# A change to a kernel

A Trainium2 kernel in raw Bass. Each change is traced through the code before it is run; then its result is given, and at the end why.

## The inputs

From the reference program:

~~~python
kernel_name = 'mk_conv_seq_d1_conv_nhwc96_fe286c'
_drawn_inputs = setup_inputs
def setup_inputs(seed: int = 0):
    np.random.seed(seed)
    _w = jnp.asarray
    def _rec_inputs():
        import jax
        import jax.numpy as jnp
        _gk = jax.random.key(seed)
        x = -9.26e-05 + 0.9999 * jax.random.normal(jax.random.fold_in(_gk, 1), (8, 512, 96, 96), jnp.float32)
        return x
    x = _rec_inputs()
    def _L0_conv_setup():
        import jax, jax.numpy as jnp
        import numpy as np
        B, C, H, W = (8, 512, 96, 96)
        CQ = C // 8
        NEG = jnp.float32(1e+30)
        ks = jax.random.split(jax.random.key(seed), 8)
        s = 0.05
        return {'x': jax.random.normal(ks[0], (B, C, H, W), jnp.float32), 'Wq': jax.random.normal(ks[1], (CQ, C), jnp.float32) * s, 'bq': jnp.zeros((CQ,), jnp.float32), 'Wk': jax.random.normal(ks[2], (CQ, C), jnp.float32) * s, 'bk': jnp.zeros((CQ,), jnp.float32), 'Wv': jax.random.normal(ks[3], (C, C), jnp.float32) * s, 'bv': jnp.zeros((C,), jnp.float32), 'gamma': jnp.full((1,), 0.1, jnp.float32)}
    _L0_conv_all = _L0_conv_setup()
    _L0_conv_in = {k: v for k, v in _L0_conv_all.items() if k in ('Wq', 'bq', 'Wk', 'bk', 'Wv', 'bv', 'gamma', )}
    del _L0_conv_all
    return {
        "x": x,
        "L0_conv_Wq": _L0_conv_in["Wq"],
        "L0_conv_bq": _L0_conv_in["bq"],
        "L0_conv_Wk": _L0_conv_in["Wk"],
        "L0_conv_bk": _L0_conv_in["bk"],
        "L0_conv_Wv": _L0_conv_in["Wv"],
        "L0_conv_bv": _L0_conv_in["bv"],
        "L0_conv_gamma": _L0_conv_in["gamma"],
    }
def setup_inputs(seed=0):
    import zlib
    import numpy as np
    out = dict(_drawn_inputs(seed))
    spreads = {'L0_conv_bq': (0.0, 0.321), 'L0_conv_bk': (0.0, 0.8), 'L0_conv_bv': (0.0, 0.8)}
    factors = {}
    for name, (base, spread) in spreads.items():
        noise = np.random.default_rng([zlib.crc32(name.encode()), seed]).standard_normal(out[name].shape)
        drawn = base * np.exp(spread * noise) if base else spread * noise
        out[name] = jnp.asarray(drawn.astype(out[name].dtype))
    for name, factor in factors.items():
        out[name] = (out[name] * factor).astype(out[name].dtype)
    return out
~~~

## The kernel

This version passes the check below. Parts that the changes do not touch are left out, as marked.

~~~python
from contextlib import ExitStack
import concourse.bass as bass
from concourse import mybir
ALU = mybir.AluOpType
ACT = mybir.ActivationFunctionType
AX_X = mybir.AxisListType.X
AX_XY = mybir.AxisListType.XY
F32 = mybir.dt.float32
F32R = mybir.dt.float32r
P = 128
N = 96
POS = N * N
ROWS = 4
CP = ROWS * N
CHUNKS = N // ROWS
ERING = 4
# ... lines 17 to 21 left out
V_HI_GROUPS, V_LO_GROUPS = (4, 6, 8, 10), (5, 7, 9, 11)
XRING = 6
CBANKS = 4
RBANKS = 3
BLOCK = 32
BLOCKS = N // BLOCK
COPIES = P // BLOCK
# ... lines 29 to 34 stand in the diff
    first = (n - B_FIRST) * B_EACH
    return list(range(first, min(first + B_EACH, CHUNKS))) if B_FIRST <= n <= B_LAST else []
def out_slot(n):
    return n % (CHUNKS - 1)
def criss_cross_attention(nc, x, x_col, x_row, wqk_t, wv_t, bqk, bv, gamma, out):
    B = x.shape[0]
    C = wv_t.shape[0]
    CT = C // P
    CQ = wqk_t.shape[1] // 2
    assert x.shape[1] == CHUNKS and x.shape[2] == P and x.shape[3] == CT * CP and 2 * CQ == P
    HALVES = 2
    halves = [slice(h * CT // HALVES, (h + 1) * CT // HALVES) for h in range(HALVES)]
    SLOT = CT * CP
    e_dram = nc.dram_tensor("e_scratch", (2, B, CHUNKS, BLOCKS, N, ROWS * BLOCK), F32, kind="Internal").ap()
    ctx = ExitStack()
    with ctx:
        def sb(name, shape, dt=F32, at=None):
            return (at or ctx).enter_context(nc.sbuf_tensor(name, shape, dt))
        def sem(name):
            return ctx.enter_context(nc.semaphore(name))
        with ExitStack() as s1:
            XA = sb("XA", [P, 2, CT, CP], F32, s1)
            Sx = sb("Sx", [P, 2, CT, CP], F32R, s1)
            E = sb("E", [P, ERING, CP], F32, s1)
            KQ = sb("KQ", [P, POS], F32, s1)
            Kg = sb("Kg", [P, 2, CP], F32, s1)
            st = sb("st", [P, 4, N], F32, s1)
            mx_c = sb("mx_c", [P, N], F32, s1)
            zs_c = sb("zs_c", [P, N], F32, s1)
# ... lines 64 to 68 left out
        Y = sb("Y", [P, CHUNKS + 1, CT, CP])
# ... lines 70 to 80 left out
        with ExitStack() as s5:
            sb("below_split", [P, CP], F32, s5)
            q_split = sb("q_split", [P, CP], F32R, s5)
        Q = sb("Q", [P, 2, CP])
        k_split = sb("k_split", [P, 2, CP], F32R)
# ... lines 86 to 93 left out
        bank = [ctx.enter_context(nc.psum_tensor(f"bank{i}", [P, 512], F32)) for i in range(8)]
        oc_ps, or_ps, proj_ps = (*bank[0:3], bank[5]), (bank[7], *bank[0:2]), bank[3:5]
        er_halves = (bank[6], bank[2])
# ... lines 97 to 102 left out
        def split_halves(a):
            return halves if a else [halves[0], slice(CT // HALVES, CT - 1)]
# ... lines 105 to 110 left out
        def mx(along):
            return mx_r[:, :] if along else mx_c[0:N, :]
        def zs(along):
            return zs_r[:, :] if along else zs_c[0:N, :]
        def weights(i):
# ... lines 116 to 118 left out
            return Pe[:, j, :] if j < PRING else Q[:, 0, :]
        def keys(i):
            return slice(0, N) if p_buffer(i) % 2 else slice(BLOCK, P)
        def no_keys(i):
            return slice(N, P) if p_buffer(i) % 2 else slice(0, BLOCK)
        def by_row(at):
            return at.rearrange("p (b r f) -> p r b f", b=BLOCKS, r=ROWS)
        def by_block(at):
            return at.rearrange("p (b r f) -> p b r f", b=BLOCKS, r=ROWS)
        def per_block(at):
            return at.rearrange("k (p q) -> k q p", q=BLOCKS).unsqueeze(2).to_broadcast((N, BLOCKS, COPIES, BLOCK))
        wqk_in, wv_in, small_in = sem("wqk_in"), sem("wv_in"), sem("small_in")
        w_hi_made, w_lo_made, gbv_made = sem("w_hi_made"), sem("w_lo_made"), sem("gbv_made")
        ident_made, zeros_made = sem("ident_made"), sem("zeros_made")
        kg_zeroed, k_zeroed = sem("kg_zeroed"), sem("k_zeroed")
        xa_in = [sem(f"xa_in{j}") for j in range(2)]
        xa_first_in = [sem(f"xa_first_in{j}") for j in range(4)]
        x_hi_made, x_lo_made, x_half_used = sem("x_hi_made"), sem("x_lo_made"), sem("x_half_used")
        qk_summed, kq_evicted = sem("qk_summed"), sem("kq_evicted")
        q_gathered, k_gathered = sem("q_gathered"), sem("k_gathered")
        kq_low_made, k_copied, e_added = sem("kq_low_made"), sem("k_copied"), sem("e_added")
        e_summed, e_maxed, e_shifted = sem("e_summed"), sem("e_maxed"), sem("e_shifted")
        e_exped, c_masked, z_summed = sem("e_exped"), sem("c_masked"), sem("z_summed")
        e_stored = [sem(f"e_stored{j}") for j in range(ERING)]
        st_turned, st_step, st_exped = sem("st_turned"), sem("st_step"), sem("st_exped")
# ... lines 144 to 149 stand in the diff
        c_moved_dve, c_moved_act, r_added = sem("c_moved_dve"), sem("c_moved_act"), sem("r_added")
        y_hi_made, y_lo_made, y_half_used = sem("y_hi_made"), sem("y_lo_made"), sem("y_half_used")
        proj_summed, out_made = sem("proj_summed"), sem("out_made")
        xres_in = [sem(f"xres_in{j}") for j in range(2)]
        out_stored, last_stored = [sem(f"out_stored{j}") for j in range(2)], sem("last_stored")
        by_dma = (*xa_in, *xa_first_in, *e_stored, *p_in, *xt_in, *xres_in, *out_stored, last_stored)
        by_pe = (x_half_used, qk_summed, e_summed, o_summed, y_half_used, proj_summed)
        by_act = (x_hi_made, kq_evicted, k_copied, q_gathered, e_exped, c_moved_act, y_hi_made)
        by_dve = (x_lo_made, e_added, e_maxed, e_shifted, z_summed, p_turned, c_moved_dve, r_added, y_lo_made, out_made, f_made)
        by_pool = (kq_low_made, k_gathered, c_masked, p_scaled)
        START = {**{s: 16 for s in by_dma}, **{s: 8 for s in (*by_pe, *by_act, *by_dve, *by_pool)}}
        def past(s, n):
            return n + START[s]
        def e_no(a, i):
            return a * (2 * CHUNKS) + i + 1
        def shift_no(a, i):
# ... lines 166 to 171 stand in the diff
            return i % PRING if i >= CHUNKS else i % PRING_C
        def p_loads(b, i):
            if p_buffer(i) == PRING:
                return b * (CHUNKS // PRING_C) + i // PRING_C + 1
            each = CHUNKS // PRING_C + CHUNKS // PRING
            return b * each + (CHUNKS // PRING_C + (i - CHUNKS) // PRING if i >= CHUNKS else i // PRING_C) + 1
# ... lines 178 to 187 left out
        def e_landed(eng, a, i):
            eng.wait_ge(e_stored[i % ERING], past(e_stored[i % ERING], 16 * (a * (2 * CHUNKS // ERING) + i // ERING + 1)))
        def batches(eng, prologue, whole, last):
# ... lines 191 to 193 left out
            last(B - 1)
        block = ctx.enter_context(nc.Block())
        @block.sync
        def _(sp):
            for s in by_dma:
                sp.sem_inc(s, START[s])
            def load_xa(a, m):
                if m >= 2:
                    sp.wait_ge(x_lo_made, past(x_lo_made, (a * CHUNKS + m - 1) * HALVES))
                else:
                    out_landed(sp, a - 1, m)
                sp.dma_start(XA[:, m % 2, :, :].rearrange("p t n -> p (t n)"), x[a, m, :, :]).then_inc(xa_in[m % 2], 16)
            def load_xa_first(m):
                if m >= 4:
                    sp.wait_ge(x_lo_made, past(x_lo_made, (m - 3) * HALVES))
                    sp.wait_ge(qk_summed, past(qk_summed, m - 3))
                sp.dma_start(xa(0, m).rearrange("p t n -> p (t n)"), x[0, m, :, :]).then_inc(xa_first_in[m % 4], 16)
            def store_row_energies(a, m):
                sp.wait_ge(e_exped, past(e_exped, e_no(a, m)))
                sp.dma_start(e_dram[1, a, m, :, :, :].rearrange("b i x -> i b x"),
# ... lines 214 to 220 stand in the diff
            def load_p(b, i):
                along, n = i // CHUNKS, i % CHUNKS
                if i == PRING:
                    sp.wait_ge(e_summed, past(e_summed, e_no(b, 2 * CHUNKS - 1)))
                else:
                    back = PRING_C if PRING < i < CHUNKS + PRING else PRING
                    sp.wait_ge(p_turned, past(p_turned, p_no(b, i - back)))
                e_landed(sp, b, n if along else CHUNKS + n)
                sp.dma_start(weights(i)[keys(i), :], e_dram[along, b, n, :, :, :].rearrange("b (p q) x -> (b p) (q x)", q=BLOCKS))\
                    .then_inc(p_in[p_buffer(i)], 16)
            def load_xt(b, along, i):
                p = x_piece(b, along, i)
                if p >= XRING:
                    sp.wait_ge(o_summed, past(o_summed, (p - XRING + 1) * PIECE))
                x_turned = x_row if along else x_col
                sp.dma_start(XT[keys(along * CHUNKS + i * PIECE // ROWS), p % XRING, :, :], x_turned[b, i, :, :, :])\
                    .then_inc(xt_in[p % XRING], 16)
            def load_xres(b, n):
                if n in (0, CHUNKS - 1):
                    sp.wait_ge(x_lo_made, past(x_lo_made, min(b + (1 if n == 0 else 2), B) * CHUNKS * HALVES))
                    out_landed(sp, b - 1 if n == 0 else b, CHUNKS - 1 if n == 0 else 0)
                else:
                    sp.wait_ge(y_lo_made, past(y_lo_made, (b * CHUNKS + n) * HALVES))
                sp.dma_start(Y[:, out_slot(n), :, :].rearrange("p t n -> p (t n)"), x[b, n, :, :])\
                    .then_inc(xres_in[n % 2], 16)
            def store_out(b, n):
                sp.wait_ge(out_made, past(out_made, (b * CHUNKS + n + 1) * CT))
                sp.dma_start(out[b, n, :, :], Y[:, out_slot(n), :, :].rearrange("p t n -> p (t n)"))\
                    .then_inc(out_stored[n % 2], 16)
            def store_last(b, c):
                n = CHUNKS - 1
                sp.wait_ge(out_made, past(out_made, (b * CHUNKS + n) * CT + c + 1))
                sp.dma_start(out[b, n, :, c * CP:(c + 1) * CP], Y[:, out_slot(n), c, :]).then_inc(last_stored, 16)
# ... lines 254 to 312 left out
            def prologue():
                sp.dma_start(raw_qk[:, :, :], wqk_t.rearrange("(t p) n -> p t n", p=P)).then_inc(wqk_in, 16)
                load_xa_first(0)
                sp.dma_start(bqk_sb[:, :], bqk).then_inc(small_in, 16)
                sp.dma_start(gamma_sb[:, :], gamma.to_broadcast((P, 1))).then_inc(small_in, 16)
                sp.dma_start(bv_sb[:, :], bv).then_inc(small_in, 16)
                for m in range(1, 4):
                    load_xa_first(m)
                for m in range(CHUNKS):
                    if m + 4 == CHUNKS:
                        sp.dma_start(raw_v[:, :, :], wv_t.rearrange("(t p) n -> p t n", p=P)).then_inc(wv_in, 16)
                        sp.wait_ge(zeros_made, 3)
# ... lines 325 to 339 left out
            def last(b):
                column_stage(b)
                row_stage(b, False)
            batches(sp, prologue, whole, last)
            for n in range(CHUNKS - 3, CHUNKS):
                out_landed(sp, B - 1, n)
        @block.gpsimd
        def _(pool):
            for s in by_pool:
                pool.sem_inc(s, START[s])
            def gather_k(a, g):
                if g == 0:
                    pool.wait_ge(kq_evicted, past(kq_evicted, (a + 1) * CHUNKS))
                    pool.wait_ge(kg_zeroed, a + 1)
                pool.wait_ge(e_summed, past(e_summed, e_no(a, CHUNKS + g - 2)))
                src = KQ[0:CQ, :].rearrange("p (h w) -> p w h", w=N)[:, g * ROWS:(g + 1) * ROWS, :]
                nc.gpsimd.tensor_copy(Kg[0:CQ, g % 2, :].rearrange("p (w h) -> p w h", w=ROWS), src)\
                    .then_inc(k_gathered, 1)
            def zero_kg(a, before=True):
                if before:
                    out_landed(pool, a - 1, KG_SLOT)
# ... lines 361 to 370 stand in the diff
                along, n = i // CHUNKS, i % CHUNKS
                if n == 0:
                    pool.wait_ge(f_made, past(f_made, b * 2 + along + 1))
                pool.wait_ge(p_in[p_buffer(i)], past(p_in[p_buffer(i)], 16 * p_loads(b, i)))
                f = F[:, along, :, n * ROWS:(n + 1) * ROWS].unsqueeze(3).to_broadcast((P, BLOCKS, ROWS, BLOCK))
                at = by_block(weights(i))
                nc.gpsimd.tensor_tensor(at, at, f, ALU.mult).then_inc(p_scaled, 1)
            def column_stage(b):
                for i in range(PRING):
                    scale(b, i)
# ... lines 381 to 387 stand in the diff
                pool.wait_ge(p_scaled, past(p_scaled, p_no(a - 1, last_scaled)))
                if m:
                    pool.wait_ge(kq_low_made, past(kq_low_made, split_no(a, m - 1) * 2))
                pool.wait_ge(kq_evicted, past(kq_evicted, a * CHUNKS + m + 1))
                at = slice(m * CP, (m + 1) * CP)
                nc.gpsimd.tensor_tensor(q_split[CQ:P, :], KQ[CQ:P, at], k_split[CQ:P, 0, :].bitcast(F32), ALU.subtract)\
                    .then_inc(kq_low_made, 1)
# ... lines 395 to 400 stand in the diff
                    a_now = a_chunks(n) if more else []
                    b_now = b_groups(n) if more else []
                    if a_now:
                        low_kq(b + 1, a_now[0], CHUNKS + n + 3)
# ... lines 405 to 416 stand in the diff
                        zero_kg(b + 1)
                    if a_now:
                        if n < A_LAST:
# ... lines 420 to 428 stand in the diff
                nc.gpsimd.affine_select(out=ident[:, :], in_=ident[:, :], compare_op=ALU.not_equal, fill=1.0,
                                        base=0, pattern=[[-1, N]], channel_multiplier=1).then_inc(ident_made, 1)
                pool.wait_ge(ident_made, 2)
                nc.gpsimd.memset(Q[CQ:P, :, :], 0.0).then_inc(zeros_made, 1)
                pool.wait_ge(zeros_made, 1)
                nc.gpsimd.memset(Pe[:, :, :], 0.0).then_inc(zeros_made, 1)
# ... lines 435 to 438 left out
                gather_k(0, 0)
                gather_k(0, 1)
                for g in range(CHUNKS):
                    if g + 2 < CHUNKS:
                        gather_k(0, g + 2)
                    mask(0, g)
# ... lines 445 to 447 left out
            def last(b):
                column_stage(b)
                row_stage(b, False)
            batches(pool, prologue, whole, last)
        @block.scalar
        def _(act):
            for s in by_act:
                act.sem_inc(s, START[s])
            def round_x(a, m, hs=range(HALVES)):
# ... lines 457 to 463 left out
                for h in hs:
# ... lines 465 to 469 left out
                    nc.scalar.activation(sx(a, m)[:, 0, cts, :], xa(a, m)[:, cts, :], ACT.Copy).then_inc(x_hi_made, 1)
            def evict_kq(a, m, before=True):
                ps = qk_ps(a, m)
                act.wait_ge(qk_summed, past(qk_summed, a * CHUNKS + m + 1))
                act.wait_ge(e_summed, past(e_summed, e_no(a, m - 2)))
                if m % 4 == 0 and before:
                    out_landed(act, a - 1, KQ_SLOT + m // 4)
                nc.scalar.activation(KQ[:, m * CP:(m + 1) * CP], ps[:, 0:CP], ACT.Identity, bias=bqk_sb[:, :])
                nc.scalar.activation(Q[0:CQ, m % 2, :], ps[CQ:P, 0:CP], ACT.Identity, bias=bqk_sb[CQ:P, :])\
                    .then_inc(kq_evicted, 1)
            def keep_kq(a, m):
# ... lines 481 to 483 left out
                nc.scalar.activation(KQ[:, m * CP:(m + 1) * CP], qk_ps(a, m)[:, 0:CP], ACT.Identity, bias=bqk_sb[:, :])
            def round_kq(a, m):
                ps = qk_ps(a, m)
                act.wait_ge(e_summed, past(e_summed, e_no(a, m - 1)))
                if m == 0:
                    act.wait_ge(p_turned, past(p_turned, p_no(a - 1, CHUNKS - 1)))
                nc.scalar.activation(k_split[:, 0, :], ps[:, 0:CP], ACT.Identity, bias=bqk_sb[:, :])
                nc.scalar.activation(q_split[0:CQ, :], ps[CQ:P, 0:CP], ACT.Identity, bias=bqk_sb[CQ:P, :])\
                    .then_inc(kq_evicted, 1)
            def copy_k(a, m):
                act.wait_ge(kq_low_made, past(kq_low_made, split_no(a, m) * 2 - 1))
                nc.scalar.activation(k_split[CQ:P, 0, :], KQ[0:CQ, m * CP:(m + 1) * CP], ACT.Copy).then_inc(k_copied, 1)
            def round_v(ct):
# ... lines 497 to 505 stand in the diff
                    at, row = slice(m * ROWS + r, m * ROWS + r + 1), by_row(E[0:N, m % ERING, :])[:, r, :, :]
                    last = nc.scalar.activation(row, row, ACT.Exp, bias=mx_r[:, at], accum_out=zs_r[:, at])
                last.then_inc(e_exped, 1)
            def gather_q(a, g):
# ... lines 510 to 518 stand in the diff
                nc.scalar.activation(to, oc_ps[i % CBANKS][:, 0:CT * N].rearrange("p (t n r) -> p t n r", t=CT, r=ROWS),
                                     ACT.Copy).then_inc(c_moved_act, 1)
            def round_y(b, n, hs=range(HALVES)):
                act.wait_ge(r_added, past(r_added, b * N + (n + 1) * ROWS))
                if n == 0:
                    act.wait_ge(o_summed, past(o_summed, o_no(b, N - 1)))
                for h in hs:
# ... lines 526 to 530 left out
                    nc.scalar.activation(Sy[:, 0, cts, :], Y[:, n + 1, cts, :], ACT.Copy).then_inc(y_hi_made, 1)
            def choose_factors(a):
                act.wait_ge(e_summed, past(e_summed, e_no(a, 2 * CHUNKS - 1)))
                nc.scalar.activation(Kg[0:N, 0, :].rearrange("k (q b p) -> k q b p", q=BLOCKS, b=COPIES),
                                     per_block(ident[:, :]), ACT.Copy).then_inc(f_chooser, 1)
            def factors(a):
                act.wait_ge(st_step, a * 7 + 3)
                nc.scalar.activation(st[0:N, 1:3, :], st[0:N, 1:3, :], ACT.Exp).then_inc(st_exped, 1)
            def column_stage(b):
                for j in range(2):
                    out_landed(act, b - 1, CHUNKS - 3 + j)
                act.wait_ge(y_lo_made, past(y_lo_made, b * CHUNKS * HALVES))
                for i in range(ERING):
                    e_landed(act, b, 2 * CHUNKS - ERING + i)
                act.wait_ge(f_made, past(f_made, b * 2 + 2))
                for g in range(CHUNKS):
                    move_column(b, g * ROWS + 1)
                    move_column(b, g * ROWS + 3)
                    if b == 0 and g in V_HI_GROUPS:
                        round_v(V_HI_GROUPS.index(g))
            def row_stage(b, more):
                round_y(b, 0)
                for n in range(CHUNKS):
# ... lines 554 to 567 left out
                            round_x(b + 1, a_now[1] + 1, (1,))
                        round_kq(b + 1, a_now[1])
                    if more and n + 1 == A_FIRST:
                        round_x(b + 1, 0)
                    unattended = n + 1 < CHUNKS <= n + 2
                    for g in b_now[:3]:
                        if g + 2 < CHUNKS:
# ... lines 575 to 580 stand in the diff
                    elif n + 1 < CHUNKS:
                        round_y(b, n + 1)
                    if a_now:
                        copy_k(b + 1, a_now[1])
                        if n == A_LAST:
                            gather_q(b + 1, 0)
                        row_exponentials(b + 1, a_now[0])
                        if n == A_LAST:
                            gather_q(b + 1, 1)
                            row_exponentials(b + 1, a_now[1])
# ... lines 591 to 596 stand in the diff
                    factors(b + 1)
            def prologue():
                act.wait_ge(wqk_in, 16)
                nc.scalar.activation(Wqk_hi[:, :, :], raw_qk[:, :, :], ACT.Copy).then_inc(w_hi_made, 1)
                round_x(0, 0)
                round_x(0, 1)
                act.wait_ge(small_in, 48)
                act.wait_ge(zeros_made, 1)
                nc.scalar.activation(k_split[CQ:P, 1, :], Q[CQ:P, 1, :], ACT.Copy).then_inc(k_zeroed, 1)
# ... lines 606 to 624 left out
            def last(b):
                column_stage(b)
                row_stage(b, False)
            batches(act, prologue, whole, last)
        @block.vector
        def _(dve):
            for s in by_dve:
                dve.sem_inc(s, START[s])
            def low_x(a, m, hs=range(HALVES)):
                for h in hs:
                    cts = split_halves(a)[h]
                    dve.wait_ge(x_hi_made, past(x_hi_made, (a * CHUNKS + m) * HALVES + h + 1))
                    nc.vector.tensor_tensor(sx(a, m)[:, 1, cts, :], xa(a, m)[:, cts, :],
                                            sx(a, m)[:, 0, cts, :].bitcast(F32), ALU.subtract).then_inc(x_lo_made, 1)
            def low_y(b, n, h):
                dve.wait_ge(y_hi_made, past(y_hi_made, (b * CHUNKS + n) * HALVES + h + 1))
                nc.vector.tensor_tensor(Sy[:, 1, halves[h], :], Y[:, n + 1, halves[h], :],
                                        Sy[:, 0, halves[h], :].bitcast(F32), ALU.subtract).then_inc(y_lo_made, 1)
            def low_v(ct):
# ... lines 644 to 650 stand in the diff
                m = mx(along)[:, n * ROWS:(n + 1) * ROWS]
                dve.wait_ge(e_summed, past(e_summed, e_no(a, i)))
                if i == CHUNKS and before:
                    out_landed(dve, a - 1, KG_SLOT)
                nc.vector.tensor_reduce(m, ps, AX_X, ALU.max, negate=True).then_inc(e_maxed, 1)
                if i == 0 and before:
                    out_landed(dve, a - 1, E_SLOT)
                e_landed(dve, a, i - ERING)
                dve.wait_ge(e_maxed, past(e_maxed, e_no(a, i)))
                nc.vector.tensor_tensor(by_row(E[0:N, i % ERING, :]), ps.rearrange("p r (b f) -> p r b f", b=BLOCKS),
                                        m.unsqueeze(2).unsqueeze(3).to_broadcast((N, ROWS, BLOCKS, BLOCK)),
                                        ALU.add).then_inc(e_shifted, 1)
            def add_energies(a, m):
                dve.wait_ge(e_summed, past(e_summed, e_no(a, m)))
                if m == 0:
                    out_landed(dve, a - 1, E_SLOT)
                e_landed(dve, a, m - ERING)
                to = by_row(E[0:N, m % ERING, :])
                for k, ps in enumerate(er_halves):
                    parts = ps[0:N, 0:2 * HALVES * N].rearrange("p (r h n) -> p r n h", r=2, h=HALVES)
                    nc.vector.tensor_reduce(to[:, 2 * k:2 * k + 2, :, :], parts, AX_X, ALU.add)\
                        .then_inc(e_added, 1)
                dve.wait_ge(e_added, past(e_added, split_no(a, m) * 2))
# ... lines 674 to 679 stand in the diff
                else:
                    dve.wait_ge(c_masked, past(c_masked, a * CHUNKS + n + 1))
                nc.vector.tensor_reduce(zs(along)[:, n * ROWS:(n + 1) * ROWS], by_row(E[0:N, i % ERING, :]), AX_XY, ALU.add)\
                    .then_inc(z_summed, 1)
            def factors(a, before=True):
                dve.wait_ge(st_turned, a + 1)
                dve.wait_ge(e_maxed, past(e_maxed, e_no(a, 2 * CHUNKS - 1)))
                if before:
                    out_landed(dve, a - 1, KG_SLOT)
                nc.vector.tensor_tensor(st[0:N, 0, :], st_ps[:, 0, :], mx(0), ALU.min).then_inc(st_step, 1)
                dve.wait_ge(st_step, a * 7 + 1)
                nc.vector.tensor_tensor(st[0:N, 1, :], st[0:N, 0, :], mx(0), ALU.subtract).then_inc(st_step, 1)
                nc.vector.tensor_tensor(st[0:N, 2, :], st[0:N, 0, :], st_ps[:, 0, :], ALU.subtract).then_inc(st_step, 1)
            def factors_of_columns(a):
# ... lines 694 to 700 stand in the diff
                nc.vector.tensor_scalar(st[0:N, 1:3, :], st[0:N, 1:3, :], gamma_sb[0:N, 0:1], None, ALU.mult)
                dve.wait_ge(st_step, steps + 6)
                nc.vector.reciprocal(st[0:N, 3, :], st[0:N, 0, :]).then_inc(st_step, 1)
                dve.wait_ge(st_step, steps + 7)
                nc.vector.tensor_tensor(st[0:N, 1, :], st[0:N, 1, :], st[0:N, 3, :], ALU.mult).then_inc(f_ready, 1)
            def factors_of_rows(a):
# ... lines 707 to 709 left out
            def take_factors(a, along):
                dve.wait_ge(f_turned, a * 2 + along + 1)
                dve.wait_ge(p_scaled, past(p_scaled, p_no(a, -1)))
                nc.vector.tensor_copy(F[:, along, :, :], f_ps[along].rearrange("p (q n) -> p q n", q=BLOCKS))\
                    .then_inc(f_made, 1)
            def turn(b, i):
                dve.wait_ge(p_scaled, past(p_scaled, p_no(b, i)))
                dve.wait_ge(o_summed, past(o_summed, o_no(b, (i - 2) * ROWS + ROWS - 1)))
                nc.vector.transpose(Pt[:, i % 2, :].rearrange("j (r p q) -> j q r p", r=ROWS, q=BLOCKS),
                                    by_block(weights(i))).then_inc(p_turned, 1)
            def move_column(b, i):
                dve.wait_ge(o_summed, past(o_summed, o_no(b, i)))
                to = Y[:, 1:, :, :].rearrange("p n t (r w) -> p t n r w", w=N)[:, :, :, :, i]
                nc.vector.tensor_copy(to, oc_ps[i % CBANKS][:, 0:CT * N].rearrange("p (t n r) -> p t n r", t=CT, r=ROWS))\
                    .then_inc(c_moved_dve, 1)
            def add_row(b, n, r):
                i = n * ROWS + r
                dve.wait_ge(o_summed, past(o_summed, o_no(b, N + i)))
                at = Y[:, n + 1, :, r * N:(r + 1) * N]
                nc.vector.tensor_tensor(at, or_ps[i % RBANKS][:, 0:CT * N].rearrange("p (t n) -> p t n", t=CT), at,
                                        ALU.add).then_inc(r_added, 1)
            def finish(b, n, c):
# ... lines 732 to 735 left out
                at = Y[:, out_slot(n), c, :]
                nc.vector.scalar_tensor_tensor(at, proj_ps[c % 2][:, 0:CP], bv_sb[:, c:c + 1], at,
                                               op0=ALU.add, op1=ALU.add).then_inc(out_made, 1)
            def column_stage(b):
# ... lines 740 to 742 left out
                for i in range(ERING):
                    e_landed(dve, b, 2 * CHUNKS - ERING + i)
                for g in range(CHUNKS):
                    turn(b, g + 1)
                    move_column(b, g * ROWS)
                    move_column(b, g * ROWS + 2)
                    if b == 0 and g in V_LO_GROUPS:
                        low_v(V_LO_GROUPS.index(g))
            def row_stage(b, more):
# ... lines 752 to 754 left out
                for r in range(ROWS):
# ... lines 756 to 830 left out
            def prologue():
                dve.wait_ge(w_hi_made, 1)
                nc.vector.tensor_tensor(Wqk_lo[:, :, :], raw_qk[:, :, :], Wqk_hi[:, :, :].bitcast(F32),
                                        ALU.subtract).then_inc(w_lo_made, 1)
# ... lines 835 to 860 left out
            def last(b):
                column_stage(b)
                row_stage(b, False)
            batches(dve, prologue, whole, last)
        @block.tensor
        def _(pe):
            for s in by_pe:
                pe.sem_inc(s, START[s])
            def project_kq(a, m):
                ps = qk_ps(a, m)
# ... lines 871 to 873 left out
                for ct in range(CT):
                    if ct % (CT // HALVES) == 0:
                        pe.wait_ge(x_lo_made, past(x_lo_made, (a * CHUNKS + m) * HALVES + ct // (CT // HALVES) + 1))
                    if a == 0 and ct == CT - 1:
                        last = nc.tensor.matmul(ps[:, 0:CP], raw_qk[:, ct, :], xa(a, m)[:, ct, :], start=False, stop=True)
                        continue
                    for n, (w, lo) in enumerate(((Wqk_hi, 0), (Wqk_hi, 1), (Wqk_lo, 0))):
                        last = nc.tensor.matmul(ps[:, 0:CP], w[:, ct, :], sx(a, m)[:, lo, ct, :],
                                                start=(ct == 0 and n == 0), stop=(ct == CT - 1 and n == 2))
                    if ct == CT // HALVES - 1:
                        last.then_inc(x_half_used, 1)
                last.then_inc(qk_summed, 1)
            def row_energies(m):
                pe.wait_ge(kq_evicted, past(kq_evicted, m + 1))
                pe.wait_ge(e_shifted, past(e_shifted, shift_no(0, m - turns(0))))
                for r in range(ROWS):
                    last = nc.tensor.matmul(er_ps(0, m)[0:N, r * N:(r + 1) * N], Q[:, m % 2, r * N:(r + 1) * N],
                                            KQ[:, m * CP + r * N:m * CP + (r + 1) * N], start=True, stop=True)
                last.then_inc(e_summed, 1)
            def split_row_energies(a, m):
# ... lines 894 to 898 left out
                for r in range(ROWS):
                    at, to = slice(r * N, (r + 1) * N), slice(r % 2 * HALVES * N, (r % 2 + 1) * HALVES * N)
                    last = nc.tensor.matmul(er_halves[r // 2][0:N, to].rearrange("p (h n) -> p h n", h=HALVES),
                                            q_split[:, at], k_split[:, :, at], start=True, stop=True)
                last.then_inc(e_summed, 1)
            def column_energies(a, g):
                pe.wait_ge(q_gathered, past(q_gathered, a * CHUNKS + g + 1))
                pe.wait_ge(k_gathered, past(k_gathered, a * CHUNKS + g + 1))
                if a and g < 2:
# ... lines 908 to 915 stand in the diff
                last.then_inc(e_summed, 1)
            def turn_stats(a):
                if a == 0:
                    pe.wait_ge(z_summed, past(z_summed, shift_no(a, CHUNKS - 1)))
                else:
                    pe.wait_ge(e_exped, past(e_exped, e_no(a, CHUNKS - 1)))
# ... lines 922 to 924 left out
            def turn_factors(a, along):
# ... lines 926 to 928 left out
                for q in range(BLOCKS):
                    last = nc.tensor.matmul(f_ps[along][:, q * N:(q + 1) * N], Kg[0:N, along, q * P:(q + 1) * P],
                                            ident[:, :] if along else st[0:N, 1, :], start=True, stop=True)
                last.then_inc(f_turned, 1)
            def attend_column(b, g, r):
                i = g * ROWS + r
                j, u = i // PIECE, i % PIECE
                if r == 0:
                    pe.wait_ge(p_turned, past(p_turned, p_no(b, g)))
# ... lines 938 to 942 left out
                for ct in range(CT):
                    last = nc.tensor.matmul(oc_ps[i % CBANKS][:, ct * N:(ct + 1) * N],
                                            XT[:, j % XRING, u, ct * P:(ct + 1) * P], Pt[:, g % 2, r * N:(r + 1) * N],
                                            start=True, stop=True)
                last.then_inc(o_summed, 1)
            def attend_row(b, n, r):
                i = n * ROWS + r
                j, u = i // PIECE, i % PIECE
                if r == 0:
                    pe.wait_ge(p_turned, past(p_turned, p_no(b, CHUNKS + n)))
# ... lines 953 to 962 left out
                for ct in range(CT):
                    last = nc.tensor.matmul(or_ps[i % RBANKS][:, ct * N:(ct + 1) * N],
                                            XT[:, j % XRING, u, ct * P:(ct + 1) * P],
                                            Pt[:, n % 2, r * N:(r + 1) * N], start=True, stop=True)
                last.then_inc(o_summed, 1)
            def project(b, n, c):
                pe.wait_ge(out_made, past(out_made, (b * CHUNKS + n) * CT + c - 1))
                at = slice(c * P, (c + 1) * P)
                for ct in range(CT):
                    if c == 0 and ct % (CT // HALVES) == 0:
                        pe.wait_ge(y_lo_made, past(y_lo_made, (b * CHUNKS + n) * HALVES + ct // (CT // HALVES) + 1))
                    for k, (w, lo) in enumerate(((Wv_hi, 0), (Wv_hi, 1), (Wv_lo, 0))):
                        last = nc.tensor.matmul(proj_ps[c % 2][:, 0:CP], w[:, ct, at], Sy[:, lo, ct, :],
                                                start=(ct == 0 and k == 0), stop=(ct == CT - 1 and k == 2))
                    if c == CT - 1 and ct == CT // HALVES - 1:
                        last.then_inc(y_half_used, 1)
                last.then_inc(proj_summed, 1)
            def column_stage(b):
                pe.wait_ge(r_added, past(r_added, b * N))
                for g in range(CHUNKS):
                    for r in range(ROWS):
                        attend_column(b, g, r)
            def row_stage(b, more):
                for n in range(2):
                    for r in range(ROWS):
# ... lines 988 to 1047 left out
            def last(b):
                column_stage(b)
                row_stage(b, False)
            batches(pe, prologue, whole, last)
# ... lines 1052 to 1076 left out
~~~

## The check

Each version is built for the chip and then run in the instruction-level simulator with its race detector on. The run must end, and the outputs must be finite and agree with the reference within bounds. A version can fail by a data race, a semaphore race, a deadlock, NaN or inf, wrong values, a read of memory that it has not written, or a refusal by the build. The simulator fills memory that was never written with NaN and refuses most reads of bytes that still belong to an earlier tile.

## Change 1, to the kernel above

~~~diff
--- before.py
+++ after.py
@@ -29,6 +29,7 @@
 A_FIRST, A_LAST = 6, 17
 B_FIRST, B_LAST = 18, 22
 B_EACH = 5
+C_SPLIT = range(1, 20, 2)
 def a_chunks(n):
     return [2 * (n - A_FIRST), 2 * (n - A_FIRST) + 1] if A_FIRST <= n <= A_LAST else []
 def b_groups(n):
@@ -144,6 +145,7 @@
         f_chooser, f_ready, f_turned, f_made = sem("f_chooser"), sem("f_ready"), sem("f_turned"), sem("f_made")
         p_in = [sem(f"p_in{j}") for j in range(PRING_C)]
         q_zeroed = sem("q_zeroed")
+        c_low_made, c_copied, c_half_added = sem("c_low_made"), sem("c_copied"), sem("c_half_added")
         p_scaled, p_turned = sem("p_scaled"), sem("p_turned")
         xt_in = [sem(f"xt_in{j}") for j in range(XRING)]
         o_summed = sem("o_summed")
@@ -166,6 +168,14 @@
             return i + 1 if a == 0 else (a + 1) * CHUNKS + i - CHUNKS + 1
         def split_no(a, m):
             return (a - 1) * CHUNKS + m + 1
+        def splits(a, g):
+            return a > 0 and g in C_SPLIT
+        def c_split_no(a, g):
+            return (a - 1) * len(C_SPLIT) + C_SPLIT.index(g) + 1
+        def of_columns(at, g):
+            return at.rearrange("p (h w) -> p w h", w=N)[:, g * ROWS:(g + 1) * ROWS, :]
+        def column_by_column(at):
+            return at.rearrange("p (w h) -> p w h", w=ROWS)
         def p_no(b, i):
             return b * (2 * CHUNKS) + i + 1
         def p_buffer(i):
@@ -214,7 +224,10 @@
                              E[0:N, m % ERING, :].rearrange("p (b x) -> p b x", b=BLOCKS))\
                     .then_inc(e_stored[m % ERING], 16)
             def store_column_energies(a, g):
-                sp.wait_ge(c_masked, past(c_masked, a * CHUNKS + g + 1))
+                if splits(a, g):
+                    sp.wait_ge(e_exped, past(e_exped, e_no(a, CHUNKS + g)))
+                else:
+                    sp.wait_ge(c_masked, past(c_masked, a * CHUNKS + g + 1))
                 sp.dma_start(e_dram[0, a, g, :, :, :].rearrange("b i x -> i b x"),
                              E[0:N, g % ERING, :].rearrange("p (b x) -> p b x", b=BLOCKS))\
                     .then_inc(e_stored[g % ERING], 16)
@@ -361,10 +374,26 @@
                     pool.wait_ge(p_scaled, past(p_scaled, p_no(a - 1, CHUNKS + B_FIRST + 3)))
                 nc.gpsimd.memset(Kg[CQ:P, :, :], 0.0).then_inc(kg_zeroed, 1)
                 pool.wait_ge(kg_zeroed, a + 1)
+            def low_columns(a, g, last_scaled):
+                pool.wait_ge(p_scaled, past(p_scaled, p_no(a - 1, last_scaled)))
+                pool.wait_ge(k_gathered, past(k_gathered, a * CHUNKS + g))
+                pool.wait_ge(c_masked, past(c_masked, a * CHUNKS + g - 1))
+                pool.wait_ge(q_gathered, past(q_gathered, a * CHUNKS + g + 1))
+                nc.gpsimd.tensor_tensor(column_by_column(q_split[CQ:P, :]), of_columns(KQ[CQ:P, :], g),
+                                        column_by_column(k_split[CQ:P, 0, :].bitcast(F32)), ALU.subtract)\
+                    .then_inc(c_low_made, 1)
+                pool.wait_ge(c_low_made, c_split_no(a, g))
+                nc.gpsimd.tensor_tensor(column_by_column(k_split[0:CQ, 1, :]), of_columns(KQ[0:CQ, :], g),
+                                        column_by_column(k_split[0:CQ, 0, :].bitcast(F32)), ALU.subtract)\
+                    .then_inc(k_gathered, 1)
             def mask(a, g):
-                pool.wait_ge(e_exped, past(e_exped, e_no(a, CHUNKS + g)))
+                if splits(a, g):
+                    pool.wait_ge(e_maxed, past(e_maxed, e_no(a, CHUNKS + g)))
+                else:
+                    pool.wait_ge(e_exped, past(e_exped, e_no(a, CHUNKS + g)))
                 at = by_block(E[0:N, g % ERING, :])
-                nc.gpsimd.affine_select(out=at, in_=at, compare_op=ALU.not_equal, fill=0.0, base=0,
+                nc.gpsimd.affine_select(out=at, in_=at, compare_op=ALU.not_equal,
+                                        fill=-1.0e30 if splits(a, g) else 0.0, base=0,
                                         pattern=[[-BLOCK, BLOCKS], [0, ROWS], [-1, BLOCK]], channel_multiplier=1)\
                     .then_inc(c_masked, 1)
             def scale(b, i):
@@ -381,7 +410,8 @@
                 for g in range(CHUNKS):
                     scale(b, g + PRING)
             def zero_q(a):
-                pool.wait_ge(e_summed, past(e_summed, e_no(a, CHUNKS - 1)))
+                pool.wait_ge(e_summed, past(e_summed, e_no(a, CHUNKS + C_SPLIT[-1])))
+                pool.wait_ge(c_masked, past(c_masked, a * CHUNKS + C_SPLIT[-1]))
                 nc.gpsimd.memset(Q[CQ:P, 1, :], 0.0).then_inc(q_zeroed, 1)
                 pool.wait_ge(q_zeroed, a)
             def low_kq(a, m, last_scaled):
@@ -395,6 +425,16 @@
                 pool.wait_ge(kq_low_made, past(kq_low_made, split_no(a, m) * 2 - 1))
                 nc.gpsimd.tensor_tensor(k_split[0:CQ, 1, :], KQ[0:CQ, at], k_split[0:CQ, 0, :].bitcast(F32), ALU.subtract)\
                     .then_inc(kq_low_made, 1)
+            def keys_of(a, g, last_scaled):
+                if g + 2 in C_SPLIT:
+                    mask(a, g)
+                    low_columns(a, g + 2, last_scaled)
+                else:
+                    if g == C_SPLIT[-1]:
+                        zero_q(a)
+                    if g + 2 < CHUNKS:
+                        gather_k(a, g + 2)
+                    mask(a, g)
             def row_stage(b, more):
                 scale(b, CHUNKS + 3)
                 for n in range(CHUNKS):
@@ -405,12 +445,9 @@
                     if b_now and b_now[0] == 0:
                         pool.wait_ge(y_lo_made, past(y_lo_made, (b * CHUNKS + n + 1) * HALVES))
                         gather_k(b + 1, 0)
-                        gather_k(b + 1, 1)
-                        zero_q(b + 1)
+                        low_columns(b + 1, 1, CHUNKS + n + 3)
                     for g in b_now[:3]:
-                        if g + 2 < CHUNKS:
-                            gather_k(b + 1, g + 2)
-                        mask(b + 1, g)
+                        keys_of(b + 1, g, CHUNKS + n + 3)
                     if n + 4 < CHUNKS:
                         scale(b, CHUNKS + n + 4)
                     if more and n == A_LAST:
@@ -420,9 +457,7 @@
                             pool.wait_ge(y_lo_made, past(y_lo_made, (b * CHUNKS + n + 2) * HALVES))
                         low_kq(b + 1, a_now[1], CHUNKS + n + 4)
                     for g in b_now[3:]:
-                        if g + 2 < CHUNKS:
-                            gather_k(b + 1, g + 2)
-                        mask(b + 1, g)
+                        keys_of(b + 1, g, min(CHUNKS + n + 4, 2 * CHUNKS - 1))
             def prologue():
                 nc.gpsimd.memset(ident[:, :], 0.0).then_inc(ident_made, 1)
                 pool.wait_ge(ident_made, 1)
@@ -497,9 +532,17 @@
                 act.wait_ge(wv_in, 16)
                 nc.scalar.activation(Wv_hi[:, ct, :], raw_v[:, ct, :], ACT.Copy).then_inc(w_hi_made, 1)
             def exponentials(a, i):
-                act.wait_ge(e_shifted, past(e_shifted, shift_no(a, i)))
-                at = E[0:N, i % ERING, :]
-                nc.scalar.activation(at, at, ACT.Exp).then_inc(e_exped, 1)
+                g = i - CHUNKS
+                if splits(a, g):
+                    act.wait_ge(c_masked, past(c_masked, a * CHUNKS + g + 1))
+                    for r in range(ROWS):
+                        at, row = slice(g * ROWS + r, g * ROWS + r + 1), by_row(E[0:N, i % ERING, :])[:, r, :, :]
+                        last = nc.scalar.activation(row, row, ACT.Exp, bias=mx_c[0:N, at], accum_out=zs_c[0:N, at])
+                    last.then_inc(e_exped, 1)
+                else:
+                    act.wait_ge(e_shifted, past(e_shifted, shift_no(a, i)))
+                    at = E[0:N, i % ERING, :]
+                    nc.scalar.activation(at, at, ACT.Exp).then_inc(e_exped, 1)
             def row_exponentials(a, m):
                 act.wait_ge(e_maxed, past(e_maxed, e_no(a, m)))
                 for r in range(ROWS):
@@ -510,9 +553,18 @@
                 if g == 0:
                     act.wait_ge(kq_evicted, past(kq_evicted, (a + 1) * CHUNKS))
                 act.wait_ge(e_summed, past(e_summed, e_no(a, CHUNKS + g - 2)))
-                src = KQ[CQ:P, :].rearrange("p (h w) -> p w h", w=N)[:, g * ROWS:(g + 1) * ROWS, :]
-                nc.scalar.activation(Q[0:CQ, g % 2, :].rearrange("p (w h) -> p w h", w=ROWS), src, ACT.Copy)\
-                    .then_inc(q_gathered, 1)
+                if splits(a, g):
+                    nc.scalar.activation(column_by_column(k_split[:, 0, :]), of_columns(KQ[:, :], g), ACT.Copy)
+                    nc.scalar.activation(column_by_column(q_split[0:CQ, :]), of_columns(KQ[CQ:P, :], g), ACT.Copy)\
+                        .then_inc(q_gathered, 1)
+                else:
+                    if a and g == C_SPLIT[-1] + 2:
+                        act.wait_ge(q_zeroed, a)
+                    nc.scalar.activation(column_by_column(Q[0:CQ, g % 2, :]), of_columns(KQ[CQ:P, :], g), ACT.Copy)\
+                        .then_inc(q_gathered, 1)
+            def copy_columns(a, g):
+                act.wait_ge(c_low_made, c_split_no(a, g))
+                nc.scalar.activation(k_split[CQ:P, 0, :], k_split[0:CQ, 0, :].bitcast(F32), ACT.Copy).then_inc(c_copied, 1)
             def move_column(b, i):
                 act.wait_ge(o_summed, past(o_summed, o_no(b, i)))
                 to = Y[:, 1:, :, :].rearrange("p n t (r w) -> p t n r w", w=N)[:, :, :, :, i]
@@ -575,6 +627,8 @@
                             gather_q(b + 1, g + 2)
                         if unattended and g == b_now[2]:
                             round_y(b, n + 1, (0,))
+                        if g + 1 in C_SPLIT:
+                            copy_columns(b + 1, g + 1)
                         exponentials(b + 1, CHUNKS + g)
                     if unattended and b_now:
                         round_y(b, n + 1, (1,))
@@ -591,6 +645,8 @@
                     for g in b_now[3:]:
                         if g + 2 < CHUNKS:
                             gather_q(b + 1, g + 2)
+                        if g + 1 in C_SPLIT:
+                            copy_columns(b + 1, g + 1)
                         exponentials(b + 1, CHUNKS + g)
                 if more:
                     choose_factors(b + 1)
@@ -644,7 +700,23 @@
                 dve.wait_ge(w_hi_made, 1 + ct + 1)
                 nc.vector.tensor_tensor(Wv_lo[:, ct, :], raw_v[:, ct, :], Wv_hi[:, ct, :].bitcast(F32), ALU.subtract)\
                     .then_inc(w_lo_made, 1)
+            def add_columns(a, g):
+                i = CHUNKS + g
+                dve.wait_ge(e_summed, past(e_summed, e_no(a, i)))
+                e_landed(dve, a, i - ERING)
+                to = by_row(E[0:N, i % ERING, :])
+                for k, ps in enumerate(er_halves):
+                    parts = ps[0:N, 0:2 * HALVES * N].rearrange("p (r h n) -> p r n h", r=2, h=HALVES)
+                    nc.vector.tensor_reduce(to[:, 2 * k:2 * k + 2, :, :], parts, AX_X, ALU.add)\
+                        .then_inc(e_shifted if k else c_half_added, 1)
+                dve.wait_ge(c_half_added, c_split_no(a, g))
+                dve.wait_ge(e_shifted, past(e_shifted, shift_no(a, i)))
+                nc.vector.tensor_reduce(mx_c[0:N, g * ROWS:(g + 1) * ROWS], to, AX_XY, ALU.max, negate=True)\
+                    .then_inc(e_maxed, 1)
             def shift(a, i, before=True):
+                if splits(a, i - CHUNKS):
+                    add_columns(a, i - CHUNKS)
+                    return
                 along, n = 1 - i // CHUNKS, i % CHUNKS
                 src = er_ps(a, n) if along else ec_ps[n % 2]
                 ps = src[0:N, 0:CP].rearrange("p (r n) -> p r n", r=ROWS)
@@ -674,6 +746,8 @@
                 nc.vector.tensor_reduce(mx_r[:, m * ROWS:(m + 1) * ROWS], to, AX_XY, ALU.max, negate=True)\
                     .then_inc(e_maxed, 1)
             def sum_z(a, i):
+                if splits(a, i - CHUNKS):
+                    return
                 along, n = 1 - i // CHUNKS, i % CHUNKS
                 if along:
                     dve.wait_ge(e_exped, past(e_exped, e_no(a, i)))
@@ -694,7 +768,8 @@
                 steps = a * 7
                 dve.wait_ge(st_exped, a + 1)
                 nc.vector.tensor_tensor(st[0:N, 3, :], st_ps[:, 1, :], st[0:N, 2, :], ALU.mult).then_inc(st_step, 1)
-                dve.wait_ge(z_summed, past(z_summed, shift_no(a, 2 * CHUNKS - 1)))
+                dve.wait_ge(z_summed, past(z_summed, shift_no(a, 2 * CHUNKS - 1) - a * len(C_SPLIT)))
+                dve.wait_ge(e_exped, past(e_exped, e_no(a, 2 * CHUNKS - 1)))
                 nc.vector.tensor_tensor(st[0:N, 0, :], st[0:N, 1, :], zs(0), ALU.mult).then_inc(st_step, 1)
                 dve.wait_ge(st_step, steps + 5)
                 nc.vector.tensor_tensor(st[0:N, 0, :], st[0:N, 0, :], st[0:N, 3, :], ALU.add).then_inc(st_step, 1)
@@ -908,8 +983,19 @@
                     pe.wait_ge(e_added, past(e_added, split_no(a, CHUNKS - 1) * 2))
                 else:
                     pe.wait_ge(e_shifted, past(e_shifted, shift_no(a, CHUNKS + g - 2)))
-                if a and g == 1:
+                if a and g == C_SPLIT[-1] + 2:
                     pe.wait_ge(q_zeroed, a)
+                    pe.wait_ge(c_half_added, c_split_no(a, C_SPLIT[-1]))
+                if splits(a, g):
+                    pe.wait_ge(c_copied, c_split_no(a, g))
+                    if g != C_SPLIT[0]:
+                        pe.wait_ge(c_half_added, c_split_no(a, g - 2))
+                    for r in range(ROWS):
+                        at, to = slice(r * N, (r + 1) * N), slice(r % 2 * HALVES * N, (r % 2 + 1) * HALVES * N)
+                        last = nc.tensor.matmul(er_halves[r // 2][0:N, to].rearrange("p (h n) -> p h n", h=HALVES),
+                                                q_split[:, at], k_split[:, :, at], start=True, stop=True)
+                    last.then_inc(e_summed, 1)
+                    return
                 for r in range(ROWS):
                     last = nc.tensor.matmul(ec_ps[g % 2][0:N, r * N:(r + 1) * N], Q[:, g % 2, r * N:(r + 1) * N],
                                             Kg[:, g % 2, r * N:(r + 1) * N], start=True, stop=True)
~~~

### Trace

1. Hunks in order.
- Constants: `C_SPLIT = range(1, 20, 2)`, the odd groups 1 to 19.
- Semaphores `c_low_made, c_copied, c_half_added`, which start at 0.
- Helpers `splits`, `c_split_no`, `of_columns`, `column_by_column`.
- SP `store_column_energies`: a split group waits on `e_exped`.
- Pool: new `low_columns` (q_split, k_split); `mask` fills -1e30 before the exponential; `zero_q` waits later; new `keys_of`; `row_stage` calls them with a `last_scaled` argument.
- ACT: `exponentials` per row with bias and accumulator; `gather_q` writes k_split and q_split; new `copy_columns`.
- DVE: new `add_columns` reading `er_halves` (banks 6 and 2); `sum_z` skips split groups; `factors_of_columns` wait counts change.
- PE: `column_energies` gains a split branch into `er_halves`.

2. Arithmetic of a split group. `gather_q` rounds group g's columns of KQ, on all partitions, into `k_split[:, 0, :]` (K high on 0:CQ, Q high on CQ:P) and Q high into `q_split[0:CQ, :]`. `low_columns` puts Q minus Q high into `q_split[CQ:P, :]`, then K minus K high into `k_split[0:CQ, 1, :]`. `copy_columns` replaces `k_split[CQ:P, 0, :]` by K high. The product is therefore q_hi·k_hi + q_lo·k_hi in half 0 and q_hi·k_lo in half 1, provided `k_split[CQ:P, 1, :]` is still the zero that the prologue's copy put there. `add_columns` sums h. The index order `(w h)` matches slice r for one column. The values are sound.

3. Is `k_split[CQ:P, 0, :]` overwritten before Pool reads Q high from it? `copy_columns` waits `c_low_made` at `c_split_no(a, g)`, which the first subtraction raises on completion. `gather_q(a, 3)` overwrites both splits only after `e_summed` of group 1. PE's group 1 waits `k_gathered`, `q_gathered` and `c_copied`, so every reader and writer lies behind it. Closed.

4. Space and aliasing. `below_split` and `q_split` are allocated in s5, which closes; then `Q = sb("Q", [P, 2, CP])` follows, so `q_split` appears to lie over `Q[:, 1, :]`. That explains the moved `zero_q`. Groups 21 and 23 use `Q[:, 1, :]`. `zero_q` runs in `keys_of` at g = 19, waits `e_summed` of group 19, and both `gather_q(a, 21)` and PE's group 21 wait `q_zeroed`. Even groups use `Q[:, 0, :]`, which the splits leave alone. Closed.

5. PSUM. Group g ≥ 3 waits `e_shifted` of g-2 and `c_half_added` of g-2, so both banks have been read. Group 1 waits `e_added` for the last row chunk. Group 21 has both waits too. The placement of `ec_ps` and `st_ps` is in omitted lines, so whether an even group shares banks 6 or 2 cannot be settled here.

6. Softmax side. `mask` waits `e_maxed`, which `add_columns` raises after reducing `to`; the maximum includes the diagonal, still an upper bound for the kept entries. `exponentials` waits `c_masked` and so sees mx_c as well. `zs_c` comes from the accumulator, and `factors_of_columns` waits `e_exped` of the last group. `z_summed` loses 10 counts a batch, and the subtraction is `a * len(C_SPLIT)` = 10a. Counts agree.

7. Order across queues, middle trip g = 8. ACT issues `gather_q(10)`, `copy_columns(9)`, then `exponentials` for 8. `copy_columns(9)` needs `low_columns(9)`, which Pool issues in `keys_of(7)` after `mask(7)`. `mask(7)` needs `e_maxed` of 7, which needs PE's group 7, whose `copy_columns(7)` ACT issued at g = 6. No cycle there, as far as PE and DVE ordering, in omitted lines, follows group order.

8. Now Pool's new wait: `pool.wait_ge(p_scaled, past(p_scaled, p_no(a - 1, last_scaled)))`. The question is whether each `last_scaled` names a scale already issued on this queue. With CHUNKS = 24, indices run 0 to 47 and `p_no(b, i)` = 48b + i + 1. `row_stage` first issues `scale(b, CHUNKS + 3)`, index 27. Trip n issues `scale(b, CHUNKS + n + 4)` under `if n + 4 < CHUNKS:`, after the first three groups. Index 47 is issued at n = 19, and no later trip issues one.

9. Trips of the B phase (n = 18 to 22, five groups each, but four at n = 22):
- n = 18, groups 0 to 4: `low_columns(b + 1, 1, CHUNKS + n + 3)` names 45. Index 45 was issued at n = 17. Satisfied. The later half names `min(46, 47)` = 46, issued in this trip. Satisfied.
- n = 19, groups 5 to 9: the first half names 46, the second 47. Both satisfied.
- n = 20, groups 10 to 14: the first half names 24 + 23 = 47, issued at n = 19. The second half is clamped by `min` to 47. Satisfied.
- n = 21, groups 15 to 19: the first half is `keys_of(b + 1, g, CHUNKS + n + 3)`, which is 24 + 24 = 48, with no `min`.

10. Is that value reached by a real call? At n = 21, `b_now[:3]` is 15, 16, 17. For g = 15, `g + 2` = 17 is in C_SPLIT, so after `mask` comes `low_columns(b + 1, 17, 48)`. With a - 1 = b its first line waits for past(48b + 49). After all 48 scales of batch b, `p_scaled` stands at past(48b + 48), one short. For g = 17 the same argument reaches `low_columns` for 19.

11. Can anything else raise `p_scaled`? The one printed increment is in `scale`, on Pool. `column_stage` covers indices 0 to CHUNKS + PRING - 1; with `row_stage` beginning at CHUNKS + 3, that hands over at 27 and gives 48 per batch. The next increment would be `scale(b + 1, 0)`, behind the blocked wait on the same in-order stream. The START offset of 8 is in both sides through `past`. The wait cannot be met.

12. Consequence: Pool stops at n = 21 of the first row stage with a next batch (B = 8). `low_columns(17)` never raises `c_low_made`, ACT stops at `copy_columns` for 17, and PE never gets `c_copied` for group 17. The low-precision steps of 18 to 20 are unaffected.

13. Remaining places. n = 22 names 49 in its first half, but groups 20 to 22 have g + 2 of 22 to 24, outside C_SPLIT, so no call uses it; the final clamped call is likewise unused. The new operands obey engine rules: Pool touches only SBUF, and DVE's reductions take a single PSUM input.

14. Weighing. The missing clamp is certain on every schedule, an unsatisfiable wait on Pool's own count. The unseen bank placement could only yield an earlier conflict, and nothing printed shows one. The forecast is a hang in the first batch's row stage at n = 21.

Verdict before the run: it deadlocks (chance of passing: 3 in 100).

### Result

The version deadlocked.

~~~text
DeadlockException: Deadlock detected!
simulate(): machine quiescent with 17 timeline(s) still parked — deadlock:
  Core 0: PL waits for an instruction of its own.
  Core 0: PL is stuck at I-5269 (EventSemaphore, just before kernel.py:382): p_scaled (Sem151) is 56 and must be >= 57. PL I-5317 (TensorTensor, kernel.py:406) would add 1, but comes 27 instructions after this wait, on the same engine; 335 more instructions would add to it.
  Core 0: DVE is stuck at I-15955 (EventSemaphore, just before kernel.py:710): e_summed (Sem126) is 97 and must be >= 98. PE I-27526 (Matmult, kernel.py:995) would add 1, but comes 5 instructions after I-27521, where PE is stuck; 294 more 
~~~

## Trying a fix

Steps 9 to 11 found this. The Pool wait of `low_columns` for group 17 sees `p_scaled` at 56, which is 48 + 8, and demands 57 for index 48. Index 47 is the last issued; the first-half `keys_of` call needs the clamp of the second.

~~~diff
--- before.py
+++ after.py
@@ -448,5 +448,5 @@
                         low_columns(b + 1, 1, CHUNKS + n + 3)
                     for g in b_now[:3]:
-                        keys_of(b + 1, g, CHUNKS + n + 3)
+                        keys_of(b + 1, g, min(CHUNKS + n + 3, 2 * CHUNKS - 1))
                     if n + 4 < CHUNKS:
                         scale(b, CHUNKS + n + 4)
~~~

At n = 21 the wait becomes index 47, or 56 with the start value, which Pool reached in trip 19. Groups 17 and 19 can then form their low parts, and the DVE wait for 98 should follow. No count or space changes. The remaining risk is a fault in the later groups or in the unseen bank placement, which the hang could have hidden; the printed waits for groups 19 to 23 appear consistent. Chance of passing: 83 in 100.

The patched version passed the check.

The pass confirms that capping the first-half index at 47 removes the unreachable wait and that groups 17 to 23 then finish within bounds. The simulator found no fault in the bank placement, which is not printed, and the patched version was not run on a chip. The patch cures the fault and gives up no part of the change. The code shows no other call with an unreachable index.

## Why change 1 failed

A wait on a count that only the same in-order queue raises is met only if enough increments are issued before it. The rule comes from the code and the message. Before the change, Pool's waits of this kind ended at index 45, within what it had issued. A chip would hang too, since Pool's queue is strict FIFO by the Trainium skill's PSUM page (chip run: not run).

The trace in hindsight. The forecast was right, and steps 8 to 11 decided it. Step 12 names `c_copied` for PE, where the earlier wait in `column_energies`, for `k_gathered` of group 17, is already unmet. The message confirms step 12's group 17 by DVE's wait, and names PE as stuck but not on which semaphore. Step 11 infers the hand-over at 27 although `PRING` is left out; the message's count confirms 48 increments. Steps 5 and 7 leave the placement of `ec_ps` and the omitted PE and DVE order open. The deadlock does not settle these, but the patched version passes, so the simulator found no fault there. Step 4's overlap of `q_split` with Q is an inference from the allocation order.

To carry over. When a change adds a wait on a count that only the waiting queue raises, and the awaited index depends on the loop trip, evaluate the index in the last trips that reach it, and compare it with the last increment issued earlier on that queue. Where two calls pass such an index, check whether both have the same cap.
